# A change to a kernel

A Trainium2 kernel in raw Bass. Each change is traced through the code before it is run; then its result is given, and at the end why.

## The inputs

From the reference program:

~~~python
kernel_name = 'mk_dlrm_tower_d1_rec_r8_524a89'
~~~

The reference program's inputs, by name, type and shape:

~~~text
dense_ctx: float32 [512, 16]
ids: int32 [512, 39]
tbl_0: float32 [1250, 16]
tbl_1: float32 [1250, 16]
tbl_2: float32 [125000, 16]
tbl_3: float32 [1250, 16]
tbl_4: float32 [1250, 16]
tbl_5: float32 [125000, 16]
tbl_6: float32 [125000, 16]
tbl_7: float32 [12500, 16]
tbl_8: float32 [125000, 16]
tbl_9: float32 [1000, 16]
tbl_10: float32 [1000, 16]
tbl_11: float32 [125000, 16]
tbl_12: float32 [1000, 16]
tbl_13: float32 [1250, 16]
tbl_14: float32 [1000, 16]
tbl_15: float32 [12500, 16]
tbl_16: float32 [1250, 16]
tbl_17: float32 [125000, 16]
tbl_18: float32 [1000, 16]
tbl_19: float32 [12500, 16]
tbl_20: float32 [12500, 16]
tbl_21: float32 [12500, 16]
tbl_22: float32 [1000, 16]
tbl_23: float32 [12500, 16]
tbl_24: float32 [12500, 16]
tbl_25: float32 [1000, 16]
tbl_26: float32 [12500, 16]
tbl_27: float32 [1000, 16]
tbl_28: float32 [125000, 16]
tbl_29: float32 [1000, 16]
tbl_30: float32 [1000, 16]
tbl_31: float32 [1250, 16]
tbl_32: float32 [1000, 16]
tbl_33: float32 [1250, 16]
tbl_34: float32 [12500, 16]
tbl_35: float32 [1250, 16]
tbl_36: float32 [1250, 16]
tbl_37: float32 [1000, 16]
tbl_38: float32 [12500, 16]
W_top1: float32 [400, 512]
b_top1: float32 [512]
W_top2: float32 [512, 256]
b_top2: float32 [256]
W_top3: float32 [256, 1]
L0_rec_w0: float32 [1521, 128]
L0_rec_w1: float32 [4992, 128]
L0_rec_w2: float32 [4992, 128]
L0_rec_b0: float32 [128]
L0_rec_b1: float32 [128]
L0_rec_b2: float32 [128]
~~~

## The kernel

This version passes the check below.

~~~python
import concourse.bass as bass
import numpy as np
from concourse import mybir
from contextlib import ExitStack
FIELDS = 39
EMB = 16
BATCH = 512
UNITS = 128
TOP1, TOP2 = 512, 256
CB = 32
CHUNKS = BATCH // CB
ROWS = CB * EMB
COLS = 128
TILES = ROWS // COLS
GATHERS = 10
SLOT_FIELDS = 128 // CB
LAST_SLOTS = FIELDS * CB - (GATHERS - 1) * 128
OFFSETS = (FIELDS + 1) // 2
PER_TILE = 128 // FIELDS
PAIR_TILES = -(-OFFSETS // PER_TILE)
PAIR_ROWS = PER_TILE * FIELDS
LAST_PAIR_ROWS = (OFFSETS - PER_TILE * (PAIR_TILES - 1)) * FIELDS
PAIR_OFFSETS = list(range(1, OFFSETS)) + [0]
PAIR_GROUPS = [[0, 1], [2, 3], [4, 5], [6]]
NP = len(PAIR_GROUPS)
SCRATCH_FIELDS = FIELDS + 5 * SLOT_FIELDS
DMA_SCRATCH = 4096
PER_BANK = 4
A_BANKS = 4
BANKS = -(-FIELDS // PER_BANK)
D_BANKS = BANKS - A_BANKS
A_FIELDS = A_BANKS * PER_BANK
D_FIELDS = FIELDS - A_FIELDS
A_RING, D_RING = 2, 3
SUMS = 4
PATTERN = ["D", "A", "D", "D", "A", "D", "A", "D", "D", "A"]
JOBS = []
for _it in range(CHUNKS + 1):
    JOBS += [(1, _it, _q) for _q in range(TILES)] if _it < CHUNKS else []
    JOBS += [(2, _it - 1, _q) for _q in range(TILES)] if _it else []
NJ = len(JOBS)
JOB_AT = {j: n for n, j in enumerate(JOBS)}
def step_at(it, q):
    return JOB_AT[(1, it, q) if q < TILES else (2, it - 1, q - TILES)]
FINISHES = [(0, 0, None, None), (0, 1, (1, 1), (1, 16)), (1, 0, (step_at(1, 0), 3), (step_at(1, 1), 3))]
for _it in range(1, CHUNKS + 1):
    if _it >= 2:
        _q = 0 if _it < CHUNKS else TILES
        FINISHES.append((2, _it - 2, (step_at(_it, _q), 3), (step_at(_it, _q + 1), 3)))
    if _it < CHUNKS - 1:
        FINISHES.append((0, _it + 1, (step_at(_it, 3), 3), (step_at(_it, 4), 3)))
    if _it < CHUNKS:
        FINISHES.append((1, _it, (step_at(_it, 4), 3), (step_at(_it, 5), 3)))
FINISHES.append((2, CHUNKS - 1, None, None))
FINISH_NO = {(k, c): f for f, (k, c, _, _) in enumerate(FINISHES)}
NORMS = [([(0, 0)], None, None, None), ([(0, 1)], (2, 0), (2, 0), (2, 4)),
         ([(1, 0)], (step_at(1, 1), 7), (step_at(1, 1), 3), (step_at(1, 2), 2))]
for _it in range(1, CHUNKS + 1):
    _items = [(0, _it + 1)] if _it < CHUNKS - 1 else []
    _items += [(1, _it)] if _it < CHUNKS else []
    _items += [(2, _it - 2)] if _it >= 2 else []
    NORMS.append((_items, (step_at(_it, 5), 7), (step_at(_it, 5), 3), (step_at(_it, 6), 2)))
NORMS.append(([(2, CHUNKS - 1)], None, None, None))
NORM_NO = {item: b for b, (items, _, _, _) in enumerate(NORMS) for item in items}
PAIRS_AT, PAIR_MATMULS_AT = {}, {}
for _c in range(1, CHUNKS):
    _it = _c - 1
    if _it == 0:
        _made = [(0, 3), (0, 8), (0, 13), (0, 18)]
        _summed = {(1, 0): [0, 1, 2, 3, 4, 5, 6]}
    else:
        _first = (step_at(_it, 0), 5) if _it == 1 else (step_at(_it - 1, 7), 12)
        _made = [_first, (step_at(_it, 0), 12), (step_at(_it, 1), 12), (step_at(_it, 2), 12)]
        _summed = {(step_at(_it, 1), 1): [0], (step_at(_it, 1), 4): [1], (step_at(_it, 1), 8): [2],
                   (step_at(_it, 2), 1): [3], (step_at(_it, 2), 4): [4], (step_at(_it, 2), 8): [5],
                   (step_at(_it, 3), 1): [6]}
    PAIRS_AT.update({at: (_c, p) for p, at in enumerate(_made)})
    PAIR_MATMULS_AT.update({at: (_c, tiles) for at, tiles in _summed.items()})
TURNS_AT = {((0, 8) if _c == 1 else (step_at(_c - 1, 3), 2)): _c for _c in range(1, CHUNKS)}
TURN_COPIES_AT = {((1, 0) if _c == 1 else (step_at(_c - 1, 3), 1)): _c for _c in range(1, CHUNKS)}
W2_PARTS = [(0, 7), (7, 14), (14, 21), (21, 27), (27, 33), (33, 39)]
W1_PARTS = [(0, 16), (16, 28), (28, 39)]
FEATURE_AT = [0, BATCH, 2 * BATCH + CB]
def cin_kernel(nc, idx_in, base_in, table, ctx_t, w0a, w0b, w1, w2, b0, b1, b2,
               w_top1, b_top1, w_top2, b_top2, w_top3, out):
    f32, f32r, i32 = mybir.dt.float32, mybir.dt.float32r, mybir.dt.int32
    ALU, ACT, AX = mybir.AluOpType, mybir.ActivationFunctionType, mybir.AxisListType
    F32_MAX = float(np.finfo(np.float32).max)
    scratch = nc.dram_tensor("x_scratch", [CHUNKS, SCRATCH_FIELDS * CB, EMB], f32, kind="Internal").ap()
    with ExitStack() as ctx:
        def sb(name, shape, dt=f32):
            return ctx.enter_context(nc.sbuf_tensor(name, shape, dt))
        def pb(name):
            return ctx.enter_context(nc.psum_tensor(name, [128, 512], f32))
        def sem(name):
            return ctx.enter_context(nc.semaphore(name))
        ids_sb = sb("ids_sb", [128, CHUNKS * GATHERS], i32)
        base_sb = sb("base_sb", [128, GATHERS], i32)
        idx = sb("idx", [128, 2, GATHERS], i32)
        gathered = sb("gathered", [128, 2, GATHERS, EMB])
        x_pairs = sb("x_pairs", [128, PAIR_TILES + 1, ROWS])
        x_rot = x_pairs[:, 0:PAIR_TILES, :]
        x_rep = x_pairs[:, PAIR_TILES, :]
        z0 = sb("z0", [128, PAIR_TILES, ROWS])
        w0_sb = sb("w0_sb", [128, PAIR_TILES, UNITS])
        w0b_sb = sb("w0b_sb", [128, PAIR_TILES, UNITS])
        ones = sb("ones", [128, 128])
        identity = sb("identity", [128, 128])
        w_raw = {k: sb(f"w{k}_raw", [128, FIELDS, UNITS]) for k in (1, 2)}
        w_hi = {k: sb(f"w{k}_hi", [128, FIELDS, UNITS], f32r) for k in (1, 2)}
        w_lo = {k: sb(f"w{k}_lo", [128, FIELDS, UNITS], f32r) for k in (1, 2)}
        t = sb("t", [128, 3, ROWS])
        squares = sb("squares", [128, ROWS])
        dsum = sb("dsum", [128, 3, CB])
        ssq = sb("ssq", [128, 3, CB])
        root = sb("root", [128, 3, CB])
        r = sb("r", [128, 3, CB])
        h = sb("h", [128, FEATURE_AT[2] + BATCH])
        prev = sb("prev", [128, 2, ROWS])
        prev_hi = {k: sb(f"prev{k}_hi", [128, 2, ROWS], f32r) for k in (1, 2)}
        prev_lo = {k: sb(f"prev{k}_lo", [128, 2, ROWS], f32r) for k in (1, 2)}
        x_col = sb("x_col", [128, 3, TILES, FIELDS + 1])
        sums = sb("sums", [128, SUMS, PER_BANK, UNITS])
        scaled = sb("scaled", [128, A_BANKS - 1, PER_BANK, UNITS])
        bias = sb("bias", [128, 3])
        top3_sb = sb("top3_sb", [128, TOP2 // 128])
        btop1_sb = sb("btop1_sb", [128, TOP1 // 128])
        btop2_sb = sb("btop2_sb", [128, TOP2 // 128])
        y_sb = sb("y_sb", [1, BATCH])
        top1_sb = w_raw[1][:, 0:12, :].rearrange("p (k a) u -> p k (a u)", k=3)
        top1c_sb = w_raw[1][0:EMB, 12:16, :].rearrange("p a u -> p (a u)")
        ctx_sb = w_raw[1][0:EMB, 16:20, :].rearrange("p a u -> p (a u)")
        top2_sb = w_raw[1][:, 20:28, :].rearrange("p (k a) u -> p k (a u)", k=TOP1 // 128)
        h1 = w_raw[2][:, 0:16, :].rearrange("p (k a) u -> p k (a u)", k=TOP1 // 128)
        h2 = w_raw[2][:, 16:24, :].rearrange("p (k a) u -> p k (a u)", k=TOP2 // 128)
        bank_a = [pb(f"bank_a{n}") for n in range(A_RING)]
        bank_d = [pb(f"bank_d{n}") for n in range(D_RING)]
        acc0 = pb("acc0")
        turned = pb("turned")
        small = pb("small")
        norm2 = small[:, 0:3 * CB]
        x_turned = small[:, 3 * CB:3 * CB + TILES * (FIELDS + 1)]
        ids_loaded = sem("ids_loaded")
        idx_made = sem("idx_made")
        gather_done = sem("gather_done")
        scratch_stored = sem("scratch_stored")
        pairs_loaded = [sem(f"pairs_loaded{p}") for p in range(NP)]
        w0_loaded = sem("w0_loaded")
        w0_folded = sem("w0_folded")
        bias_loaded = sem("bias_loaded")
        w_loaded = {k: sem(f"w{k}_loaded") for k in (1, 2)}
        w_hi_made = {k: sem(f"w{k}_hi_made") for k in (1, 2)}
        w_lo_made = {k: sem(f"w{k}_lo_made") for k in (1, 2)}
        ones_made = sem("ones_made")
        identity_made = sem("identity_made")
        pairs_made = sem("pairs_made")
        pairs_summed = sem("pairs_summed")
        x_turn_done = sem("x_turn_done")
        x_col_made = sem("x_col_made")
        a_ready = sem("a_ready")
        a_scaled = sem("a_scaled")
        a_added = sem("a_added")
        d_ready = sem("d_ready")
        d_added = sem("d_added")
        merged = sem("merged")
        turn_done = sem("turn_done")
        biased = sem("biased")
        squared = sem("squared")
        values_summed = sem("values_summed")
        squares_summed = sem("squares_summed")
        norm_done = sem("norm_done")
        root_done = sem("root_done")
        r_step = sem("r_step")
        h_ready = sem("h_ready")
        prev_made = {k: sem(f"prev{k}_made") for k in (1, 2)}
        prev_hi_made = {k: sem(f"prev{k}_hi_made") for k in (1, 2)}
        prev_lo_made = {k: sem(f"prev{k}_lo_made") for k in (1, 2)}
        top_loaded = sem("top_loaded")
        top_bias_loaded = sem("top_bias_loaded")
        h1_ps = sem("h1_ps")
        h1_done = sem("h1_done")
        h2_ps = sem("h2_ps")
        h2_done = sem("h2_done")
        y_ps = sem("y_ps")
        y_done = sem("y_done")
        y_stored = sem("y_stored")
        PAIR_LOADS = [sum(PER_TILE * g[0] + kk < OFFSETS for kk in range(PER_TILE)) + (PER_TILE if g[0] == 0 else 0)
                      for g in PAIR_GROUPS]
        R_STEPS = 4
        def d_fields_of(d):
            return min(PER_BANK, D_FIELDS - d * PER_BANK)
        def d_count(n, d):
            return n * D_FIELDS + min(PER_BANK * (d + 1), D_FIELDS)
        def x_of(c, q, m):
            return x_col[:, c % 3, q, m:m + 1]
        def bdim(ap):
            return ap.rearrange("p (b e) -> p b e", e=EMB)
        def feature_columns(items):
            k, c = items[0]
            first = h[:, FEATURE_AT[k] + c * CB:FEATURE_AT[k] + (c + 1) * CB]
            ats = [FEATURE_AT[k] + c * CB for k, c in items]
            steps = {b - a for a, b in zip(ats, ats[1:])} or {CB}
            assert len(steps) == 1
            return bass.AP(first.tensor, first.offset, [first.ap[0], [steps.pop(), len(items)], [1, CB]])
        block = ctx.enter_context(nc.Block())
        @block.gpsimd
        def _(pool):
            def make_rows(c):
                nc.gpsimd.tensor_tensor(out=idx[:, c % 2, :], in0=ids_sb[:, c * GATHERS:(c + 1) * GATHERS],
                                        in1=base_sb[:, :], op=ALU.add).then_inc(idx_made, 1)
            def start_chunk(c):
                if c >= 1:
                    pool.wait_ge(gather_done, c * 16 * GATHERS)
                if c >= 2:
                    pool.wait_ge(scratch_stored, (c - 1) * 48)
                pool.wait_ge(idx_made, c + 1)
                if c + 1 < CHUNKS:
                    make_rows(c + 1)
            def gather(c, j):
                n = 128 if j < GATHERS - 1 else LAST_SLOTS
                nc.gpsimd.indirect_dma_start(
                    out=gathered[0:n, c % 2, j, :], out_offset=None, in_=table[:, :],
                    in_offset=bass.IndirectOffsetOnAxis(ap=idx[0:n, c % 2, j:j + 1], axis=0)
                ).then_inc(gather_done, 16)
            def add_bank(n, a):
                pool.wait_ge(a_scaled, A_BANKS * n + a + 1)
                if a > 1:
                    pool.wait_ge(a_added, A_BANKS * n + a - 1)
                nc.gpsimd.tensor_tensor(out=sums[:, n % SUMS, :, :], in0=sums[:, n % SUMS, :, :],
                                        in1=scaled[:, a - 1, :, :], op=ALU.add).then_inc(a_added, 1)
            def halve(n):
                pool.wait_ge(a_added, A_BANKS * n + A_BANKS - 1)
                nc.gpsimd.tensor_tensor(out=sums[:, n % SUMS, 0:2, :], in0=sums[:, n % SUMS, 0:2, :],
                                        in1=sums[:, n % SUMS, 2:4, :], op=ALU.add).then_inc(a_added, 1)
            def low(k, c):
                pool.wait_ge(prev_hi_made[k], c + 1)
                nc.gpsimd.tensor_tensor(out=prev_lo[k][:, c % 2, :], in0=prev[:, k - 1, :],
                                        in1=prev_hi[k][:, c % 2, :].bitcast(f32),
                                        op=ALU.subtract).then_inc(prev_lo_made[k], 1)
            pool.wait_ge(ids_loaded, 32)
            make_rows(0)
            start_chunk(0)
            for j in range(GATHERS):
                gather(0, j)
            nc.gpsimd.memset(ones[:, :], 1.0).then_inc(ones_made, 1)
            pool.wait_ge(ones_made, 1)
            nc.gpsimd.affine_select(out=identity[:, :], in_=ones[:, :], pattern=[[-1, 128]], base=0,
                                    channel_multiplier=1, compare_op=ALU.is_equal,
                                    fill=0.0).then_inc(identity_made, 1)
            start_chunk(1)
            for j in range(GATHERS):
                gather(1, j)
            low(1, 0)
            for a in range(1, A_BANKS):
                add_bank(0, a)
            halve(0)
            for n in range(NJ):
                k, c, q = JOBS[n]
                it, place = (c, q) if k == 1 else (c + 1, q + TILES)
                lows = [(k + 1, c) for items, _, _, at in NORMS if at and at[0] == n for k, c in items if k < 2]
                per_step = 3 if it == 0 else 2
                first = place * per_step if it + 2 < CHUNKS else GATHERS
                if it + 2 < CHUNKS and place == 0:
                    start_chunk(it + 2)
                for a in range(1, A_BANKS):
                    if n + 1 < NJ:
                        add_bank(n + 1, a)
                    if a <= per_step and first + a - 1 < GATHERS:
                        gather(it + 2, first + a - 1)
                    if a == A_BANKS - 1 and lows:
                        low(*lows[0])
                if n + 1 < NJ:
                    halve(n + 1)
                for item in lows[1:]:
                    low(*item)
        @block.sync
        def _(sp):
            def store_chunk(c):
                g = gathered[:, c % 2, :, :]
                dst = scratch[c, :, :]
                full = (GATHERS - 1) * 128
                sp.wait_ge(gather_done, (c + 1) * 16 * GATHERS)
                sp.dma_start(dst[0:full, :].rearrange("(j p) e -> p j e", p=128),
                             g[:, 0:GATHERS - 1, :]).then_inc(scratch_stored, 16)
                sp.dma_start(dst[full:full + LAST_SLOTS, :].rearrange("(j p) e -> p j e", p=LAST_SLOTS),
                             g[0:LAST_SLOTS, GATHERS - 1:GATHERS, :]).then_inc(scratch_stored, 16)
                sp.dma_start(dst[FIELDS * CB:SCRATCH_FIELDS * CB, :].rearrange("(j p) e -> p j e", p=128),
                             g[:, 0:5, :]).then_inc(scratch_stored, 16)
            def load_pairs(c, p):
                rows = scratch[c, :, :].rearrange("(m b) e -> m (b e)", b=CB)
                tiles = PAIR_GROUPS[p]
                for kk in range(PER_TILE):
                    at = slice(kk * FIELDS, (kk + 1) * FIELDS)
                    if p == 0:
                        sp.dma_start(x_rep[at, :], rows[0:FIELDS, :]).then_inc(pairs_loaded[p], 16)
                    offsets = [PAIR_OFFSETS[PER_TILE * i + kk] for i in tiles if PER_TILE * i + kk < OFFSETS]
                    if offsets:
                        first = rows[offsets[0]:offsets[0] + FIELDS, :]
                        window = bass.AP(first.tensor, first.offset,
                                         [[ROWS, FIELDS], [PER_TILE * ROWS, len(offsets)], [1, ROWS]])
                        sp.dma_start(x_rot[at, tiles[0]:tiles[0] + len(offsets), :],
                                     window).then_inc(pairs_loaded[p], 16)
            sp.dma_start(ids_sb[:, :], idx_in).then_inc(ids_loaded, 16)
            sp.dma_start(base_sb[:, :], base_in).then_inc(ids_loaded, 16)
            store_chunk(0)
            for c in range(CHUNKS):
                sp.wait_ge(scratch_stored, (c + 1) * 48)
                if c:
                    sp.wait_ge(pairs_made, c * NP)
                    sp.wait_ge(x_turn_done, c)
                for p in range(NP):
                    load_pairs(c, p)
                if c + 1 < CHUNKS:
                    store_chunk(c + 1)
                if c == 2:
                    sp.wait_ge(w_lo_made[1], len(W1_PARTS))
                    sp.wait_ge(w_lo_made[2], len(W2_PARTS))
                    sp.dma_start(top1c_sb, w_top1[3 * 128:3 * 128 + EMB, :]).then_inc(top_loaded, 16)
                    sp.dma_start(ctx_sb, ctx_t).then_inc(top_loaded, 16)
                    sp.dma_start(top1_sb, w_top1[0:3 * 128, :].rearrange("(k p) n -> p k n", p=128)
                                 ).then_inc(top_loaded, 16)
                    sp.dma_start(top2_sb, w_top2.rearrange("(k p) n -> p k n", p=128)).then_inc(top_loaded, 16)
            sp.wait_ge(y_done, 1)
            sp.dma_start(out, y_sb[:, :]).then_inc(y_stored, 16)
            sp.wait_ge(y_stored, 16)
        @block.scalar
        def _(act):
            def split_high(k, part, lo, hi):
                act.wait_ge(w_loaded[k], 16 * (part + 1))
                nc.scalar.activation(w_hi[k][:, lo:hi, :], w_raw[k][:, lo:hi, :], ACT.Copy).then_inc(w_hi_made[k], 1)
            def scale_bank(n, a):
                k, c, q = JOBS[n]
                at = A_BANKS * n + a
                act.wait_ge(a_ready, at + 1)
                if a == 0:
                    if n >= SUMS:
                        act.wait_ge(turn_done, n - SUMS + 1)
                    to = sums[:, n % SUMS, :, :]
                else:
                    if n >= 1:
                        act.wait_ge(a_added, A_BANKS * (n - 1) + a)
                    to = scaled[:, a - 1, :, :]
                for i in range(PER_BANK):
                    op = nc.scalar.activation(to[:, i, :], bank_a[at % A_RING][:, i * UNITS:(i + 1) * UNITS], ACT.Copy,
                                              scale=x_of(c, q, a * PER_BANK + i))
                op.then_inc(a_scaled, 1)
            def copy_x(c):
                act.wait_ge(x_turn_done, c + 1)
                if c >= 3:
                    act.wait_ge(d_added, d_count(JOB_AT[2, c - 3, TILES - 1], D_BANKS - 1))
                nc.scalar.activation(x_col[:, c % 3, :, :], x_turned.rearrange("p (q m) -> p q m", m=FIELDS + 1),
                                     ACT.Copy).then_inc(x_col_made, 1)
            def finish(k, c):
                f = FINISH_NO[k, c]
                if k == 0:
                    act.wait_ge(pairs_summed, c + 1)
                else:
                    act.wait_ge(turn_done, JOB_AT[k, c, TILES - 1] + 1)
                ps = acc0 if k == 0 else turned
                if c:
                    if k < 2:
                        act.wait_ge(prev_made[k + 1], c)
                    else:
                        act.wait_ge(values_summed, FINISH_NO[k, c - 1] + 1)
                nc.scalar.activation(t[:, k, :], ps[:, :], ACT.Identity, bias=bias[:, k:k + 1]).then_inc(biased, 1)
                if f:
                    act.wait_ge(squares_summed, f)
                nc.scalar.activation(squares[:, :], ps[:, :], ACT.Square, bias=bias[:, k:k + 1]).then_inc(squared, 1)
            def roots(b):
                ks = [k for k, _ in NORMS[b][0]]
                act.wait_ge(norm_done, b + 1)
                if b:
                    act.wait_ge(r_step, b * R_STEPS)
                nc.scalar.activation(root[:, ks[0]:ks[-1] + 1, :],
                                     norm2[:, ks[0] * CB:(ks[-1] + 1) * CB].rearrange("p (k b) -> p k b", b=CB),
                                     ACT.Sqrt).then_inc(root_done, 1)
            def high(k, c):
                act.wait_ge(prev_made[k], c + 1)
                nc.scalar.activation(prev_hi[k][:, c % 2, :], prev[:, k - 1, :],
                                     ACT.Copy).then_inc(prev_hi_made[k], 1)
            act.dma_start(w0_sb[0:PAIR_ROWS, :, :], w0a).then_inc(w0_loaded, 16)
            act.dma_start(w0b_sb[0:PAIR_ROWS, :, :], w0b).then_inc(w0_loaded, 16)
            for k, b in enumerate((b0, b1, b2)):
                act.dma_start(bias[:, k:k + 1], b).then_inc(bias_loaded, 16)
            for part, (lo, hi) in enumerate(W1_PARTS):
                if part:
                    act.wait_ge(w_loaded[1], 16 * part)
                act.dma_start(w_raw[1][:, lo:hi, :], w1[:, lo:hi, :]).then_inc(w_loaded[1], 16)
            for part, (lo, hi) in enumerate(W1_PARTS):
                split_high(1, part, lo, hi)
            act.wait_ge(pairs_loaded[NP - 1], PAIR_LOADS[NP - 1] * 16)
            act.dma_start(top3_sb[:, :], w_top3).then_inc(top_bias_loaded, 16)
            act.dma_start(btop1_sb[:, :], b_top1).then_inc(top_bias_loaded, 16)
            act.dma_start(btop2_sb[:, :], b_top2).then_inc(top_bias_loaded, 16)
            act.dma_start(w_raw[2][:, 0:W2_PARTS[0][1], :], w2[:, 0:W2_PARTS[0][1], :]).then_inc(w_loaded[2], 16)
            act.wait_ge(bias_loaded, 48)
            copy_x(0)
            finish(0, 0)
            roots(0)
            high(1, 0)
            for a in range(A_BANKS):
                scale_bank(0, a)
            for n in range(NJ):
                highs = [(k + 1, c) for items, _, _, at in NORMS if at and at[0] == n for k, c in items if k < 2]
                if n < len(W2_PARTS):
                    lo, hi = W2_PARTS[n]
                    split_high(2, n, lo, hi)
                    if n + 1 < len(W2_PARTS):
                        lo, hi = W2_PARTS[n + 1]
                        act.dma_start(w_raw[2][:, lo:hi, :], w2[:, lo:hi, :]).then_inc(w_loaded[2], 16)
                for a in range(A_BANKS):
                    if n + 1 < NJ:
                        scale_bank(n + 1, a)
                    if (n, a) in TURN_COPIES_AT:
                        copy_x(TURN_COPIES_AT[n, a])
                    for b, (_, _, at, _) in enumerate(NORMS):
                        if at == (n, a):
                            roots(b)
                    for k, c, at, _ in FINISHES:
                        if at == (n, a):
                            finish(k, c)
                    if a >= 2 and a - 2 < len(highs):
                        high(*highs[a - 2])
            finish(2, CHUNKS - 1)
            roots(len(NORMS) - 1)
            act.wait_ge(top_bias_loaded, 3 * 16)
            tops = [acc0, bank_a[0], bank_a[1], bank_d[0]]
            for n in range(TOP1 // 128):
                act.wait_ge(h1_ps, n + 1)
                nc.scalar.activation(h1[:, n, :], tops[n][:, :], ACT.Relu,
                                     bias=btop1_sb[:, n:n + 1]).then_inc(h1_done, 1)
            for n in range(TOP2 // 128):
                act.wait_ge(h2_ps, n + 1)
                nc.scalar.activation(h2[:, n, :], bank_d[1 + n][:, :], ACT.Relu,
                                     bias=btop2_sb[:, n:n + 1]).then_inc(h2_done, 1)
            act.wait_ge(y_ps, 1)
            nc.scalar.copy(y_sb[:, :], turned[0:1, :]).then_inc(y_done, 1)
        @block.tensor
        def _(pe):
            def three_terms(bank, k, c, q, m, count):
                at = slice(q * COLS, (q + 1) * COLS)
                lo, hi = prev_lo[k][:, c % 2, at], prev_hi[k][:, c % 2, at]
                to = bank[:, 0:count * UNITS]
                w_h = w_hi[k][:, m:m + count, :].rearrange("p m u -> p (m u)")
                w_l = w_lo[k][:, m:m + count, :].rearrange("p m u -> p (m u)")
                nc.tensor.matmul(to, lo, w_h, start=True, stop=False)
                nc.tensor.matmul(to, hi, w_l, start=False, stop=False)
                return nc.tensor.matmul(to, hi, w_h, start=False, stop=True)
            def bank_for_act(n, a):
                k, c, q = JOBS[n]
                at = A_BANKS * n + a
                if n == 0:
                    m = a * PER_BANK
                    pe.wait_ge(w_lo_made[1], 1 + sum(m >= lo for lo, _ in W1_PARTS[1:]))
                if (k, c, q) == (2, 0, 0) and a == 0:
                    pe.wait_ge(w_lo_made[2], len(W2_PARTS))
                if q == 0 and a == 0:
                    pe.wait_ge(prev_lo_made[k], c + 1)
                if at >= A_RING:
                    pe.wait_ge(a_scaled, at - A_RING + 1)
                three_terms(bank_a[at % A_RING], k, c, q, a * PER_BANK, PER_BANK).then_inc(a_ready, 1)
            def bank_for_dve(n, d):
                k, c, q = JOBS[n]
                at = D_BANKS * n + d
                if n == 0:
                    pe.wait_ge(w_lo_made[1], len(W1_PARTS))
                if at >= D_RING:
                    pe.wait_ge(d_added, d_count(*divmod(at - D_RING, D_BANKS)))
                three_terms(bank_d[at % D_RING], k, c, q, A_FIELDS + d * PER_BANK,
                            d_fields_of(d)).then_inc(d_ready, 1)
            def turn_sums(n):
                k, c, q = JOBS[n]
                pe.wait_ge(merged, n + 1)
                if q == 0 and n >= TILES:
                    k, c, _ = JOBS[n - 1]
                    pe.wait_ge(squared, FINISH_NO[k, c] + 1)
                nc.tensor.transpose(turned[:, q * COLS:(q + 1) * COLS], sums[:, n % SUMS, 0, :],
                                    identity[:, :]).then_inc(turn_done, 1)
            def turn_x(c):
                pe.wait_ge(pairs_loaded[0], (c + 1) * PAIR_LOADS[0] * 16)
                if c:
                    pe.wait_ge(x_col_made, c)
                if begun["norms"]:
                    pe.wait_ge(r_step, begun["norms"] * R_STEPS)
                begun["turns"] += 1
                for q in range(TILES):
                    op = nc.tensor.transpose(x_turned[:, q * (FIELDS + 1):(q + 1) * (FIELDS + 1)],
                                             x_rep[0:FIELDS + 1, q * COLS:(q + 1) * COLS],
                                             identity[0:FIELDS + 1, 0:FIELDS + 1])
                op.then_inc(x_turn_done, 1)
            def pair_matmul(c, tile):
                group = [p for p in range(NP) if tile in PAIR_GROUPS[p]][0]
                if tile == 0 and c:
                    pe.wait_ge(squared, FINISH_NO[0, c - 1] + 1)
                if tile == PAIR_GROUPS[group][0]:
                    pe.wait_ge(pairs_made, c * NP + group + 1)
                rows = LAST_PAIR_ROWS if tile == PAIR_TILES - 1 else PAIR_ROWS
                mm = nc.tensor.matmul(acc0[:, :], w0_sb[0:rows, tile, :], z0[0:rows, tile, :],
                                      start=(tile == 0), stop=(tile == PAIR_TILES - 1))
                if tile == PAIR_TILES - 1:
                    mm.then_inc(pairs_summed, 1)
            def norms(b):
                items = NORMS[b][0]
                ks = [k for k, _ in items]
                pe.wait_ge(squares_summed, max(FINISH_NO[item] for item in items) + 1)
                if b:
                    pe.wait_ge(r_step, b * R_STEPS)
                pe.wait_ge(x_col_made, begun["turns"])
                begun["norms"] += 1
                nc.tensor.matmul(norm2[:, ks[0] * CB:(ks[-1] + 1) * CB], ones[:, :],
                                 ssq[:, ks[0]:ks[-1] + 1, :].rearrange("p k b -> p (k b)"),
                                 start=True, stop=True).then_inc(norm_done, 1)
            begun = {"turns": 0, "norms": 0}
            pe.wait_ge(identity_made, 1)
            turn_x(0)
            pe.wait_ge(w0_folded, 2)
            for tile in range(PAIR_TILES):
                pair_matmul(0, tile)
            norms(0)
            for a in range(A_BANKS):
                bank_for_act(0, a)
            for n in range(NJ):
                d = a = 0
                for place, whose in enumerate(PATTERN):
                    if whose == "D":
                        bank_for_dve(n, d)
                        d += 1
                    else:
                        if n + 1 < NJ:
                            bank_for_act(n + 1, a)
                        a += 1
                    if place == 5 and n:
                        turn_sums(n - 1)
                    if (n, place) in TURNS_AT:
                        turn_x(TURNS_AT[n, place])
                    if (n, place) in PAIR_MATMULS_AT:
                        c, tiles = PAIR_MATMULS_AT[n, place]
                        for tile in tiles:
                            pair_matmul(c, tile)
                    for b, (_, at, _, _) in enumerate(NORMS):
                        if at == (n, place):
                            norms(b)
            N1, N2 = TOP1 // 128, TOP2 // 128
            tops = [acc0, bank_a[0], bank_a[1], bank_d[0]]
            feats = [(top1c_sb, ctx_sb)] + \
                    [(top1_sb[:, k, :], h[:, FEATURE_AT[k]:FEATURE_AT[k] + BATCH]) for k in range(3)]
            def top1(n, k):
                w, x = feats[k]
                return nc.tensor.matmul(tops[n][:, :], w[:, n * 128:(n + 1) * 128], x, start=(k == 0), stop=(k == 3))
            pe.wait_ge(top_loaded, 4 * 16)
            pe.wait_ge(h_ready, len(NORMS) - 2)
            pe.wait_ge(a_scaled, A_BANKS * NJ)
            pe.wait_ge(squared, FINISH_NO[0, CHUNKS - 1] + 1)
            for n in range(2):
                for k in range(3):
                    top1(n, k)
            turn_sums(NJ - 1)
            for k in range(3):
                top1(2, k)
            norms(len(NORMS) - 1)
            pe.wait_ge(d_added, NJ * D_FIELDS)
            for k in range(3):
                top1(3, k)
            pe.wait_ge(h_ready, len(NORMS))
            for n in range(N1):
                top1(n, 3).then_inc(h1_ps, 1)
            pe.wait_ge(top_bias_loaded, 3 * 16)
            for k in range(N1):
                pe.wait_ge(h1_done, k + 1)
                for n in range(N2):
                    mm = nc.tensor.matmul(bank_d[1 + n][:, :], top2_sb[:, k, n * 128:(n + 1) * 128], h1[:, k, :],
                                          start=(k == 0), stop=(k == N1 - 1))
                    if k == N1 - 1:
                        mm.then_inc(h2_ps, 1)
            for k in range(N2):
                pe.wait_ge(h2_done, k + 1)
                mm = nc.tensor.matmul(turned[0:1, :], top3_sb[:, k:k + 1], h2[:, k, :],
                                      start=(k == 0), stop=(k == N2 - 1))
            mm.then_inc(y_ps, 1)
        @block.vector
        def _(dve):
            def split_low(k, part, lo, hi):
                dve.wait_ge(w_hi_made[k], part + 1)
                nc.vector.tensor_tensor(out=w_lo[k][:, lo:hi, :], in0=w_raw[k][:, lo:hi, :],
                                        in1=w_hi[k][:, lo:hi, :].bitcast(f32),
                                        op=ALU.subtract).then_inc(w_lo_made[k], 1)
            def make_pairs(c, p):
                tiles = PAIR_GROUPS[p]
                count = len(tiles)
                dve.wait_ge(pairs_loaded[p], (c + 1) * (PAIR_LOADS[p] * 16))
                if c and p == 0:
                    dve.wait_ge(pairs_summed, c)
                rows = LAST_PAIR_ROWS if tiles[-1] == PAIR_TILES - 1 else PAIR_ROWS
                nc.vector.tensor_tensor(out=z0[0:rows, tiles[0]:tiles[0] + count, :],
                                        in0=x_rep[0:rows, :].unsqueeze(1).to_broadcast([rows, count, ROWS]),
                                        in1=x_rot[0:rows, tiles[0]:tiles[0] + count, :],
                                        op=ALU.mult).then_inc(pairs_made, 1)
            def add_field(n, u):
                k, c, q = JOBS[n]
                d, i = divmod(u, PER_BANK)
                at = n * D_FIELDS + u
                if i == 0:
                    dve.wait_ge(d_ready, D_BANKS * n + d + 1)
                if u < 2:
                    dve.wait_ge(a_added, A_BANKS * (n + 1))
                else:
                    dve.wait_ge(d_added, at - 1)
                total = sums[:, n % SUMS, u % 2, :]
                nc.vector.scalar_tensor_tensor(
                    out=total, in0=bank_d[(D_BANKS * n + d) % D_RING][:, i * UNITS:(i + 1) * UNITS],
                    scalar=x_of(c, q, A_FIELDS + u), in1=total, op0=ALU.mult, op1=ALU.add).then_inc(d_added, 1)
            def merge(n):
                dve.wait_ge(d_added, (n + 1) * D_FIELDS)
                nc.vector.tensor_tensor(out=sums[:, n % SUMS, 0, :], in0=sums[:, n % SUMS, 0, :],
                                        in1=sums[:, n % SUMS, 1, :], op=ALU.add).then_inc(merged, 1)
            def sum_values(k, c):
                dve.wait_ge(biased, FINISH_NO[k, c] + 1)
                nc.vector.tensor_reduce(dsum[:, k, :], bdim(t[:, k, :]), AX.X, ALU.add).then_inc(values_summed, 1)
            def sum_squares(k, c):
                dve.wait_ge(squared, FINISH_NO[k, c] + 1)
                nc.vector.tensor_reduce(ssq[:, k, :], bdim(squares[:, :]), AX.X, ALU.add).then_inc(squares_summed, 1)
            def span_of(b):
                ks = [k for k, _ in NORMS[b][0]]
                return slice(ks[0], ks[-1] + 1)
            def reciprocal_step(b, step):
                s = span_of(b)
                if step == 0:
                    dve.wait_ge(root_done, b + 1)
                    nc.vector.reciprocal(r[:, s, :], root[:, s, :]).then_inc(r_step, 1)
                    return
                dve.wait_ge(r_step, b * R_STEPS + step)
                if step == 1:
                    sq = norm2[:, s.start * CB:s.stop * CB].rearrange("p (k b) -> p k b", b=CB)
                    nc.vector.scalar_tensor_tensor(out=root[:, s, :], in0=sq, scalar=F32_MAX, in1=r[:, s, :],
                                                   op0=ALU.min, op1=ALU.mult).then_inc(r_step, 1)
                if step == 2:
                    nc.vector.scalar_tensor_tensor(out=root[:, s, :], in0=root[:, s, :], scalar=-0.5, in1=r[:, s, :],
                                                   op0=ALU.mult, op1=ALU.mult).then_inc(r_step, 1)
                if step == 3:
                    nc.vector.scalar_tensor_tensor(out=r[:, s, :], in0=root[:, s, :], scalar=1.5, in1=r[:, s, :],
                                                   op0=ALU.add, op1=ALU.mult).then_inc(r_step, 1)
            def features(b):
                s = span_of(b)
                dve.wait_ge(r_step, (b + 1) * R_STEPS)
                dve.wait_ge(values_summed, max(FINISH_NO[item] for item in NORMS[b][0]) + 1)
                nc.vector.tensor_tensor(out=feature_columns(NORMS[b][0]), in0=r[:, s, :], in1=dsum[:, s, :],
                                        op=ALU.mult).then_inc(h_ready, 1)
            def make_prev(b, k, c):
                dve.wait_ge(r_step, (b + 1) * R_STEPS)
                if c:
                    dve.wait_ge(prev_lo_made[k], c)
                if c >= 2:
                    dve.wait_ge(d_ready, D_BANKS * (JOB_AT[k, c - 2, TILES - 1] + 1))
                nc.vector.tensor_tensor(out=bdim(prev[:, k - 1, :]), in0=bdim(t[:, k - 1, :]),
                                        in1=r[:, k - 1, :].unsqueeze(2).to_broadcast([128, CB, EMB]),
                                        op=ALU.mult).then_inc(prev_made[k], 1)
            dve.wait_ge(w0_loaded, 32)
            full = slice(0, PAIR_TILES - 1)
            nc.vector.tensor_tensor(out=w0_sb[0:PAIR_ROWS, full, :], in0=w0_sb[0:PAIR_ROWS, full, :],
                                    in1=w0b_sb[0:PAIR_ROWS, full, :], op=ALU.add).then_inc(w0_folded, 1)
            last = PAIR_TILES - 1
            nc.vector.tensor_tensor(out=w0_sb[0:FIELDS, last, :], in0=w0_sb[0:FIELDS, last, :],
                                    in1=w0b_sb[0:FIELDS, last, :], op=ALU.add).then_inc(w0_folded, 1)
            for part, (lo, hi) in enumerate(W1_PARTS):
                split_low(1, part, lo, hi)
            for p in range(NP):
                make_pairs(0, p)
            sum_values(0, 0)
            sum_squares(0, 0)
            for step in range(R_STEPS):
                reciprocal_step(0, step)
            make_prev(0, 1, 0)
            features(0)
            for n in range(NJ):
                for u in range(D_FIELDS):
                    add_field(n, u)
                    if u == 1 and n:
                        merge(n - 1)
                    for b, (items, _, _, at) in enumerate(NORMS):
                        if at and at[0] == n:
                            since = u - at[1]
                            if since in (0, 1, 2, 3):
                                reciprocal_step(b, since)
                            prevs = [(k + 1, c) for k, c in items if k < 2]
                            if since in (4, 6) and since // 2 - 2 < len(prevs):
                                make_prev(b, *prevs[since // 2 - 2])
                            if since == 5:
                                features(b)
                    for k, c, _, at in FINISHES:
                        if at == (n, u):
                            sum_values(k, c)
                        if at and at == (n, u - 3):
                            sum_squares(k, c)
                    if (n, u) in PAIRS_AT:
                        make_pairs(*PAIRS_AT[n, u])
                    if u == 20 and n < len(W2_PARTS):
                        split_low(2, n, *W2_PARTS[n])
            merge(NJ - 1)
            sum_values(2, CHUNKS - 1)
            sum_squares(2, CHUNKS - 1)
            for step in range(R_STEPS):
                reciprocal_step(len(NORMS) - 1, step)
            features(len(NORMS) - 1)
def kernel(**inputs):
    import concourse.bacc as bacc
    from concourse.bass_utils import run_bass_kernel_spmd
    def lay(a):
        return np.ascontiguousarray(a)
    tables = [np.asarray(inputs[f"tbl_{f}"]) for f in range(FIELDS)]
    starts = np.concatenate([[0], np.cumsum([a.shape[0] for a in tables])])[:FIELDS].astype(np.int32)
    slot_fields = GATHERS * SLOT_FIELDS
    def slots(a):
        a = a.reshape(CHUNKS, CB, FIELDS).transpose(0, 2, 1)
        a = np.concatenate([a, np.zeros((CHUNKS, slot_fields - FIELDS, CB), a.dtype)], axis=1)
        a = a.reshape(CHUNKS, GATHERS, SLOT_FIELDS * CB)
        return lay(a.transpose(2, 0, 1).reshape(128, CHUNKS * GATHERS))
    order_a = np.zeros((PAIR_ROWS, PAIR_TILES), np.int64)
    order_b = np.zeros((PAIR_ROWS, PAIR_TILES), np.int64)
    for n, k in enumerate(PAIR_OFFSETS):
        for i in range(FIELDS):
            j = (i + k) % FIELDS
            at = (n % PER_TILE * FIELDS + i, n // PER_TILE)
            order_a[at], order_b[at] = i * FIELDS + j, j * FIELDS + i
    w0 = np.asarray(inputs["L0_rec_w0"])
    def units_first(w):
        return lay(w.reshape(FIELDS, UNITS, UNITS).transpose(1, 0, 2))
    arrays = {
        "ids": slots(np.asarray(inputs["ids"])),
        "bases": lay(slots(np.broadcast_to(starts, (BATCH, FIELDS)))[:, 0:GATHERS]),
        "table": lay(np.concatenate(tables, axis=0)),
        "ctx_t": lay(np.asarray(inputs["dense_ctx"]).T),
        "w0a": lay(w0[order_a]),
        "w0b": lay(w0[order_b]),
        "w1": units_first(np.asarray(inputs["L0_rec_w1"])),
        "w2": units_first(np.asarray(inputs["L0_rec_w2"])),
        "b0": lay(np.asarray(inputs["L0_rec_b0"]).reshape(UNITS, 1)),
        "b1": lay(np.asarray(inputs["L0_rec_b1"]).reshape(UNITS, 1)),
        "b2": lay(np.asarray(inputs["L0_rec_b2"]).reshape(UNITS, 1)),
        "w_top1": lay(inputs["W_top1"]),
        "b_top1": lay(np.asarray(inputs["b_top1"]).reshape(TOP1 // 128, 128).T),
        "w_top2": lay(inputs["W_top2"]),
        "b_top2": lay(np.asarray(inputs["b_top2"]).reshape(TOP2 // 128, 128).T),
        "w_top3": lay(np.asarray(inputs["W_top3"]).reshape(TOP2 // 128, 128).T),
    }
    nc = bacc.Bacc("TRN2", target_bir_lowering=False, num_devices=1, dynamic_dma_scratch_size=DMA_SCRATCH)
    args = [nc.dram_tensor(f"in_{name}", a.shape, mybir.dt.from_np(a.dtype), kind="ExternalInput").ap()
            for name, a in arrays.items()]
    args.append(nc.dram_tensor("scores", (1, BATCH), mybir.dt.float32, kind="ExternalOutput").ap())
    cin_kernel(nc, *args)
    got = run_bass_kernel_spmd(nc, [{f"in_{name}": a for name, a in arrays.items()}], core_ids=[0])
    return got.results[0]["scores"].reshape(BATCH, 1)
~~~

## The check

Each version is built for the chip and then run in the instruction-level simulator with its race detector on. The run must end, and the outputs must be finite and agree with the reference within bounds. A version can fail by a data race, a semaphore race, a deadlock, NaN or inf, wrong values, a read of memory that it has not written, or a refusal by the build. The simulator fills memory that was never written with NaN and refuses most reads of bytes that still belong to an earlier tile. The race detector takes semaphore waits and drains, with what follows from them, as order. Queue order serves between TensorE's matmuls and transposes, except in the row-tile case below; on another engine it does not order a compute instruction's write after an earlier compute instruction's read, whatever the distance. It also counts as data races, when nothing orders them, two engines on one PSUM bank and 32-partition quadrant, reads included; two matmuls from different row tiles of one tiling mode into one bank and quadrant; and two Pool instructions in which different Q7 cores both read or both write the same 16 partitions, the cores being counted from each operand's start partition. A wait on an engine's compute instruction covers its earlier compute instructions. Most reads of SBUF or PSUM bytes last written under another tensor's name are refused, padding included.

## Change 1, to the kernel above

~~~diff
--- before.py
+++ after.py
@@ -32,7 +32,8 @@
 A_FIELDS = A_BANKS * PER_BANK
 D_FIELDS = FIELDS - A_FIELDS
 A_RING, D_RING = 2, 3
-SUMS = 4
+SUMS = 5
+LEAD = 6
 PATTERN = ["D", "A", "D", "D", "A", "D", "A", "D", "D", "A"]
 JOBS = []
 for _it in range(CHUNKS + 1):
@@ -42,42 +43,51 @@
 JOB_AT = {j: n for n, j in enumerate(JOBS)}
 def step_at(it, q):
     return JOB_AT[(1, it, q) if q < TILES else (2, it - 1, q - TILES)]
-FINISHES = [(0, 0, None, None), (0, 1, (1, 1), (1, 16)), (1, 0, (step_at(1, 0), 3), (step_at(1, 1), 3))]
+FINISHES = [(0, 0, None, None), (0, 1, (1, 0), (1, 5)), (1, 0, (step_at(1, 0), 3), (step_at(1, 1), 3))]
 for _it in range(1, CHUNKS + 1):
     if _it >= 2:
         _q = 0 if _it < CHUNKS else TILES
         FINISHES.append((2, _it - 2, (step_at(_it, _q), 3), (step_at(_it, _q + 1), 3)))
     if _it < CHUNKS - 1:
-        FINISHES.append((0, _it + 1, (step_at(_it, 3), 3), (step_at(_it, 4), 3)))
+        FINISHES.append((0, _it + 1, (step_at(_it, 3), 0), (step_at(_it, 3), 14)))
     if _it < CHUNKS:
         FINISHES.append((1, _it, (step_at(_it, 4), 3), (step_at(_it, 5), 3)))
 FINISHES.append((2, CHUNKS - 1, None, None))
 FINISH_NO = {(k, c): f for f, (k, c, _, _) in enumerate(FINISHES)}
-NORMS = [([(0, 0)], None, None, None), ([(0, 1)], (2, 0), (2, 0), (2, 4)),
+NORMS = [([(0, 0)], None, None, None), ([(0, 1)], (1, 6), (1, 2), (1, 16)),
          ([(1, 0)], (step_at(1, 1), 7), (step_at(1, 1), 3), (step_at(1, 2), 2))]
 for _it in range(1, CHUNKS + 1):
-    _items = [(0, _it + 1)] if _it < CHUNKS - 1 else []
-    _items += [(1, _it)] if _it < CHUNKS else []
+    if _it < CHUNKS - 1:
+        NORMS.append(([(0, _it + 1)], (step_at(_it, 4), 1), (step_at(_it, 4), 0), (step_at(_it, 4), 6)))
+    _items = [(1, _it)] if _it < CHUNKS else []
     _items += [(2, _it - 2)] if _it >= 2 else []
     NORMS.append((_items, (step_at(_it, 5), 7), (step_at(_it, 5), 3), (step_at(_it, 6), 2)))
 NORMS.append(([(2, CHUNKS - 1)], None, None, None))
+HALVES_AT = {}
+for _b, (_items, _, _, _at) in enumerate(NORMS):
+    for _k, _c in _items:
+        if _at and _k < 2:
+            if _c == (1 if _k == 0 else 0):
+                HALVES_AT[_k + 1, _c] = (2, 0) if _k == 0 else (step_at(1, 2), 1)
+            else:
+                HALVES_AT[_k + 1, _c] = (step_at(_c - 1, 5), 0) if _k == 0 else (step_at(_c, 6), 1)
 NORM_NO = {item: b for b, (items, _, _, _) in enumerate(NORMS) for item in items}
 PAIRS_AT, PAIR_MATMULS_AT = {}, {}
 for _c in range(1, CHUNKS):
     _it = _c - 1
     if _it == 0:
-        _made = [(0, 3), (0, 8), (0, 13), (0, 18)]
-        _summed = {(1, 0): [0, 1, 2, 3, 4, 5, 6]}
+        _made = [(0, 1), (0, 6), (0, 11), (0, 16)]
+        _summed = {(0, 5): [0, 1], (0, 7): [2, 3], (0, 9): [4, 5], (1, 0): [6]}
     else:
-        _first = (step_at(_it, 0), 5) if _it == 1 else (step_at(_it - 1, 7), 12)
-        _made = [_first, (step_at(_it, 0), 12), (step_at(_it, 1), 12), (step_at(_it, 2), 12)]
-        _summed = {(step_at(_it, 1), 1): [0], (step_at(_it, 1), 4): [1], (step_at(_it, 1), 8): [2],
-                   (step_at(_it, 2), 1): [3], (step_at(_it, 2), 4): [4], (step_at(_it, 2), 8): [5],
-                   (step_at(_it, 3), 1): [6]}
+        _first = (step_at(_it, 0), 2) if _it == 1 else (step_at(_it - 1, 7), 12)
+        _made = [_first, (step_at(_it, 0), 12), (step_at(_it, 1), 12), (step_at(_it, 2), 5)]
+        _summed = {(step_at(_it, 0), 5): [0], (step_at(_it, 0), 8): [1], (step_at(_it, 1), 1): [2],
+                   (step_at(_it, 1), 4): [3], (step_at(_it, 2), 1): [4], (step_at(_it, 2), 4): [5],
+                   (step_at(_it, 2), 8): [6]}
     PAIRS_AT.update({at: (_c, p) for p, at in enumerate(_made)})
     PAIR_MATMULS_AT.update({at: (_c, tiles) for at, tiles in _summed.items()})
-TURNS_AT = {((0, 8) if _c == 1 else (step_at(_c - 1, 3), 2)): _c for _c in range(1, CHUNKS)}
-TURN_COPIES_AT = {((1, 0) if _c == 1 else (step_at(_c - 1, 3), 1)): _c for _c in range(1, CHUNKS)}
+TURNS_AT = {((0, 4) if _c == 1 else (step_at(_c - 1, 3), 2)): _c for _c in range(1, CHUNKS)}
+TURN_COPIES_AT = {((0, 2) if _c == 1 else (step_at(_c - 1, 3), 1)): _c for _c in range(1, CHUNKS)}
 W2_PARTS = [(0, 7), (7, 14), (14, 21), (21, 27), (27, 33), (33, 39)]
 W1_PARTS = [(0, 16), (16, 28), (28, 39)]
 FEATURE_AT = [0, BATCH, 2 * BATCH + CB]
@@ -222,12 +232,17 @@
                     out=gathered[0:n, c % 2, j, :], out_offset=None, in_=table[:, :],
                     in_offset=bass.IndirectOffsetOnAxis(ap=idx[0:n, c % 2, j:j + 1], axis=0)
                 ).then_inc(gather_done, 16)
-            def add_bank(n, a):
-                pool.wait_ge(a_scaled, A_BANKS * n + a + 1)
+            def add_bank(at):
+                n, a = divmod(at, A_BANKS)
+                if n >= NJ or a == 0:
+                    return
+                pool.wait_ge(a_scaled, at + 1)
                 if a > 1:
                     pool.wait_ge(a_added, A_BANKS * n + a - 1)
                 nc.gpsimd.tensor_tensor(out=sums[:, n % SUMS, :, :], in0=sums[:, n % SUMS, :, :],
                                         in1=scaled[:, a - 1, :, :], op=ALU.add).then_inc(a_added, 1)
+                if a == A_BANKS - 1:
+                    halve(n)
             def halve(n):
                 pool.wait_ge(a_added, A_BANKS * n + A_BANKS - 1)
                 nc.gpsimd.tensor_tensor(out=sums[:, n % SUMS, 0:2, :], in0=sums[:, n % SUMS, 0:2, :],
@@ -251,28 +266,22 @@
             for j in range(GATHERS):
                 gather(1, j)
             low(1, 0)
-            for a in range(1, A_BANKS):
-                add_bank(0, a)
-            halve(0)
+            for at in range(LEAD):
+                add_bank(at)
             for n in range(NJ):
                 k, c, q = JOBS[n]
                 it, place = (c, q) if k == 1 else (c + 1, q + TILES)
-                lows = [(k + 1, c) for items, _, _, at in NORMS if at and at[0] == n for k, c in items if k < 2]
                 per_step = 3 if it == 0 else 2
                 first = place * per_step if it + 2 < CHUNKS else GATHERS
                 if it + 2 < CHUNKS and place == 0:
                     start_chunk(it + 2)
-                for a in range(1, A_BANKS):
-                    if n + 1 < NJ:
-                        add_bank(n + 1, a)
-                    if a <= per_step and first + a - 1 < GATHERS:
+                for a in range(A_BANKS):
+                    add_bank(A_BANKS * n + LEAD + a)
+                    if 1 <= a <= per_step and first + a - 1 < GATHERS:
                         gather(it + 2, first + a - 1)
-                    if a == A_BANKS - 1 and lows:
-                        low(*lows[0])
-                if n + 1 < NJ:
-                    halve(n + 1)
-                for item in lows[1:]:
-                    low(*item)
+                    for item, at in HALVES_AT.items():
+                        if at == (n, a):
+                            low(*item)
         @block.sync
         def _(sp):
             def store_chunk(c):
@@ -328,9 +337,11 @@
             def split_high(k, part, lo, hi):
                 act.wait_ge(w_loaded[k], 16 * (part + 1))
                 nc.scalar.activation(w_hi[k][:, lo:hi, :], w_raw[k][:, lo:hi, :], ACT.Copy).then_inc(w_hi_made[k], 1)
-            def scale_bank(n, a):
+            def scale_bank(at):
+                n, a = divmod(at, A_BANKS)
+                if n >= NJ:
+                    return
                 k, c, q = JOBS[n]
-                at = A_BANKS * n + a
                 act.wait_ge(a_ready, at + 1)
                 if a == 0:
                     if n >= SUMS:
@@ -398,10 +409,9 @@
             finish(0, 0)
             roots(0)
             high(1, 0)
-            for a in range(A_BANKS):
-                scale_bank(0, a)
+            for at in range(LEAD):
+                scale_bank(at)
             for n in range(NJ):
-                highs = [(k + 1, c) for items, _, _, at in NORMS if at and at[0] == n for k, c in items if k < 2]
                 if n < len(W2_PARTS):
                     lo, hi = W2_PARTS[n]
                     split_high(2, n, lo, hi)
@@ -409,8 +419,7 @@
                         lo, hi = W2_PARTS[n + 1]
                         act.dma_start(w_raw[2][:, lo:hi, :], w2[:, lo:hi, :]).then_inc(w_loaded[2], 16)
                 for a in range(A_BANKS):
-                    if n + 1 < NJ:
-                        scale_bank(n + 1, a)
+                    scale_bank(A_BANKS * n + LEAD + a)
                     if (n, a) in TURN_COPIES_AT:
                         copy_x(TURN_COPIES_AT[n, a])
                     for b, (_, _, at, _) in enumerate(NORMS):
@@ -419,8 +428,9 @@
                     for k, c, at, _ in FINISHES:
                         if at == (n, a):
                             finish(k, c)
-                    if a >= 2 and a - 2 < len(highs):
-                        high(*highs[a - 2])
+                    for item, at in HALVES_AT.items():
+                        if at == (n, a):
+                            high(*item)
             finish(2, CHUNKS - 1)
             roots(len(NORMS) - 1)
             act.wait_ge(top_bias_loaded, 3 * 16)
@@ -446,9 +456,11 @@
                 nc.tensor.matmul(to, lo, w_h, start=True, stop=False)
                 nc.tensor.matmul(to, hi, w_l, start=False, stop=False)
                 return nc.tensor.matmul(to, hi, w_h, start=False, stop=True)
-            def bank_for_act(n, a):
+            def bank_for_act(at):
+                n, a = divmod(at, A_BANKS)
+                if n >= NJ:
+                    return
                 k, c, q = JOBS[n]
-                at = A_BANKS * n + a
                 if n == 0:
                     m = a * PER_BANK
                     pe.wait_ge(w_lo_made[1], 1 + sum(m >= lo for lo, _ in W1_PARTS[1:]))
@@ -517,8 +529,8 @@
             for tile in range(PAIR_TILES):
                 pair_matmul(0, tile)
             norms(0)
-            for a in range(A_BANKS):
-                bank_for_act(0, a)
+            for at in range(LEAD):
+                bank_for_act(at)
             for n in range(NJ):
                 d = a = 0
                 for place, whose in enumerate(PATTERN):
@@ -526,8 +538,7 @@
                         bank_for_dve(n, d)
                         d += 1
                     else:
-                        if n + 1 < NJ:
-                            bank_for_act(n + 1, a)
+                        bank_for_act(A_BANKS * n + LEAD + a)
                         a += 1
                     if place == 5 and n:
                         turn_sums(n - 1)
~~~

### Trace

1. Hunks in order.
- `SUMS` 4→5 and new `LEAD = 6`: `sums` gains a slot, and A banks run 6 ahead instead of 4.
- `FINISHES`: (0,1) moves to ACT (1,0), DVE (1,5); (0,it+1) moves to ACT (step 3,0), DVE (step 3,14).
- `NORMS`: (0,1) is earlier; (0,it+1) gets its own batch at step 4. New `HALVES_AT` places `high` and `low`.
- `_made`, `_summed`, `TURNS_AT`, `TURN_COPIES_AT` are earlier: `z0`, `acc0`, `x_turned`, `x_col`.
- Pool: `add_bank(at)` calls `halve`; the loop runs a=0..3; `low` is placed by `HALVES_AT`.
- ACT: `scale_bank(at)`; `high` is placed by `HALVES_AT`.
- PE: `bank_for_act(at)`.

2. Space. Per partition: ids 640, `gathered` 1280, `x_pairs` 16384, `z0` 14336, w0 pair 7168, ones and identity 1024, six weight tensors 6×19968 = 119808, `t` 6144, `squares` 2048, four statistics 1536, `h` 6272, `prev` 4096, hi/lo 16384, `x_col` 1920, `sums` 10240, `scaled` 6144, `y_sb` 2048, about 170 small. The total is about 217,640. The Trainium skill, "SBUF — State Buffer", gives 224 KiB active; less the 4096 scratch that is 225,280. About 7.5 KiB stay free.

3. Numbering. Jobs 0–3 are (1,0,q), 4–7 (1,1,q), 8–11 (2,0,q), 12–15 (1,2,q). So step_at(it,q) = 8it−4+q, NJ = 128, D_FIELDS = 23. In trip n, slot a handles at = 4n+6+a: a=0,1 give job n+1 banks 2,3, and a=2,3 give job n+2 banks 0,1. PE's A places are 1, 4, 6, 9. The last bank, 511, falls in trip 126, a=1, so `a_scaled` still reaches 512.

4. Counts. `a_added` still rises in the order a1, a2, a3, halve per job, so `4(n-1)+a`, `4n+a-1` and `4(n+1)` keep their meaning. `scale_bank` for job m=n+2 at a==0 waits `turn_done >= m-4`, which is turn_sums(n−3), issued in PE trip n−2. That is also the last reader of slot m%5.

5. Prologue. Banks 4 and 5 are job 1 (1,0,1), which needs `prev_hi[1]` and `prev_lo[1]` slot 0 and `x_col` slot 0. TensorE first waits for `w_lo_made[1]` ≥3 in `bank_for_dve(0,0)`, but banks 4 and 5 use fields 0–7, part 0, already waited at bank 0. `scale_bank(5)` waits `a_added` ≥1, Pool's add_bank(1), which follows low(1,0). No cycle forms.

6. Chunk changes: are the halves ready in time?
- Job 4 (1,1,0) bank 0 is PE trip 2 place 6 and needs `prev_lo_made[1]` ≥2. The chain runs: matmuls up to PE (1,0); finish ACT (1,0); `sum_squares` DVE (1,8); norms PE (1,6); roots ACT (1,2); reciprocal DVE (1,16–19); `make_prev` (1,20); high and low at (2,0). DVE (1,8) needs D bank 2, PE place 3, before place 6. DVE (1,20) needs D bank 5, place 8. ACT (2,0) needs only PE (2,1).
- Job 8 (2,0,0) bank 0 is PE (6,6). finish(1,0) at ACT (4,3) needs turn_sums(3) at PE (4,5). Squares DVE (5,6), norms PE (5,7), roots ACT (5,3), `make_prev` DVE (6,6), needing D bank 1 at place 2. high at ACT (6,1) needs PE (6,4). Closed. `w_lo_made[2]` ≥6 comes at DVE (5,20).
- Job 12 (1,2,0) bank 0 is PE (10,6); high(1,2) is at (9,0). finish(0,2) ACT (7,0), squares DVE (7,17), norms PE (8,1), roots ACT (8,0), `make_prev` DVE (8,10).
- Job 16 (2,1,0) bank 0 is PE (14,6); high(2,1) is at step_at(1,6) = job 10.
Later chunks shift by 8.

7. Order of `FINISHES` against the counts. ACT: (0,1)@1, (1,0)@4, (0,2)@7, (1,1)@8, (2,0)@12, (0,3)@15, rising. DVE squares: (1,8), (5,6), (7,17), (9,6), (13,6). `finish` waits `squares_summed >= f`: (0,2) at ACT (7,0) needs DVE (5,6); (1,1) at ACT (8,3) needs DVE (7,17). `NORMS` positions on PE are (1,6), (5,7), (8,1), (9,7), (16,1), rising on all three engines. For it=16, steps 5 and 6 are jobs 125 and 126, with items [(2,14)] only.

8. `t` reuse. finish(0,2) waits `prev_made[1]` ≥2, from DVE (1,20); finish(0,3) at ACT (15,0) needs DVE (8,10). finish(1,1) at (8,3) needs `prev_made[2]` ≥1, from DVE (6,6). All come earlier.

9. `ssq`, `r`, `dsum` on DVE: does each new write follow its earlier reader?
- `ssq[:,k]`: the earlier `norms` read is covered by `root_done` through `norm_done`.
- `r[:,0]` is written by reciprocal step 0 at (8,6) and was read by `make_prev` (1,20) and `features` (1,21). Later `add_field` waits on `d_added` cover earlier DVE instructions. Batch (1,1) writes `r[:,1]` at (10,2) after reads at (6,6–7), covered the same way.
- `dsum` is similarly many waits apart.

10. The `small` bank. turn_x(2) at PE (7,2) waits `r_step` for 3 batches, DVE (6,5). `copy_x` ACT (7,1) reads it. norms at PE (8,1) waits `x_col_made >= turns`. roots (8,0) follows `norm_done`. norms (9,7) waits `r_step` ≥16, DVE (8,9). turn_x(1) at PE (0,4) waits `r_step` ≥4; `copy_x(1)` is at ACT (0,2), after PE (0,6), and before job 4's scales in trip 2.

11. `x_col` slot reuse. copy_x(3) at ACT (15,1) waits `d_added` for job 11. ACT's own reads of slot 0 for job 11 are covered, since DVE's add_field(11,0) waited `a_added` ≥48, which follows `a_scaled`. copy_x(2) at (7,1) precedes job 12's first scale at (10,2).

12. Pairs.
- c=1: made at DVE (0,1), (0,6), (0,11), (0,16); summed at PE (0,5), (0,7), (0,9), (1,0). u=11 needs D bank 2 (place 3) and u=16 needs D bank 4 (place 7, issued before the matmuls at 7). Closed.
- c=2: made (4,2), (4,12), (5,12), (6,5); summed (4,5), (4,8), (5,1), (5,4), (6,1), (6,4), (6,8). u=12 needs D bank 3, place 5. DVE (6,5) lies between reciprocal steps, and the `r_step` chain is clear.
- Loads for c=2 need `x_turn_done` ≥2, `pairs_made` ≥8 and the gathers of chunk 2 in Pool trips 0–3: with per_step 3, a=1..3 give ten gathers. Gather 9 is at Pool (3,1), behind add_bank(19), which needs no pairs of chunk 2.
- c=3: the first group is at DVE (11,12). Its loads need turn_x(2) at (7,2); the gathers finish in Pool trip 8.

13. `prev_hi` and `prev_lo` slots. make_prev waits `d_ready` through the last job of chunk c−2. PE's A banks of that job are issued earlier, so that wait covers them. `prev` is rewritten only after `prev_lo_made >= c`, and low itself follows high.

14. `turned`. turn_sums(n) with q==0 waits `squared` of the previous job's finish. turn_sums(4) at PE (5,5) needs ACT (4,3); turn_sums(8) at (9,5) needs ACT (8,3). ACT (4,3) needs PE (4,9), which is earlier.

15. Tail. `h_ready >= len(NORMS)-2` covers every batch up to [(1,15),(2,13)]; [(2,14)] and [(2,15)] remain for the full wait. PE trip 127 has no A banks. turn_sums(124) at (125,5) needs finish(1,15), which precedes it in iteration 15's placement: FINISHES puts (1,15) at step_at(15,4) = 120, waiting turn_sums(119) at PE (120,5). Job 123 is (2,14,3), so turn_sums(124) needs finish(2,14) at ACT (124,3), which waits turn_sums(123) at PE (124,5). Closed.

16. Forecast. No cycle, race or overflow turned up. The riskiest new access is job 8's first A bank at PE (6,6) reading `prev_lo[2]`, closed by `pe.wait_ge(prev_lo_made[k], c + 1)` with high and low at (6,1). A pass is expected.

Verdict before the run: it passes the check (chance of passing: 77 in 100).

### Result

The version passed the check. It also gave the right result on a Trainium2 chip.

## Why change 1 passed

A near version deadlocked:

~~~text
DeadlockException: Deadlock detected!
simulate(): machine quiescent with 7 timeline(s) still parked — deadlock:
  Core 0: PE waits for PL, PL waits for ACT, ACT waits for PE.
  Core 0: PE is stuck at I-11526 (EventSemaphore, just before kernel.py:456): prev2_lo_made (Sem143) is 15 and must be >= 16. PL I-1900 (TensorTensor, kernel.py:252) would add 1, but PL is stuck at it.
  Core 0: PL is stuck at I-1900 (TensorTensor, kernel.py:252): prev2_hi_made (Sem141) is 15 and must be >= 16. ACT I-5732 (Activation, kernel.py:390) would add 1, but comes 5 instructions after I-5726, where ACT is stuck.
[cut]
~~~

From that version to this one:

~~~diff
--- before.py
+++ after.py
@@ -71,5 +71,5 @@
                 HALVES_AT[_k + 1, _c] = (2, 0) if _k == 0 else (step_at(1, 2), 1)
             else:
-                HALVES_AT[_k + 1, _c] = (step_at(_c - 1, 5), 0) if _k == 0 else (step_at(_c, 6), 2)
+                HALVES_AT[_k + 1, _c] = (step_at(_c - 1, 5), 0) if _k == 0 else (step_at(_c, 6), 1)
 NORM_NO = {item: b for b, (items, _, _, _) in enumerate(NORMS) for item in items}
 PAIRS_AT, PAIR_MATMULS_AT = {}, {}
~~~

Job (2,15,0) is the tight place. `JOBS` has no layer-1 jobs at `_it == CHUNKS`, so it is job 124, not 128. With `LEAD = 6` its first A bank, at = 496 = 4·122+6+2, falls in trip 122, slot 2 (TensorE place 6). There TensorE waits `prev_lo_made[2]` ≥ 16. The halves also sit in trip 122, because `step_at(15, 6)` is 122.

In each slot ScalarE runs `scale_bank` before `high`. With `(step_at(_c, 6), 2)`, `scale_bank(496)` waits `a_ready` ≥ 497 from TensorE, TensorE waits for `low`, and `low` waits for the `high` queued behind that scale. The message shows this cycle: both semaphores are at 15 and need 16, and ACT I-5732 comes 5 instructions after I-5726, likely that scale.

With `(step_at(_c, 6), 1)`, `high` follows `scale_bank(495)`, which needs only TensorE place 4. `make_prev` at VectorE (122,6) needs the D bank of place 2, and `low` follows `add_bank(495)`. All of these precede place 6.

The rule comes from the code: the halves must be placed in a slot before the scale of the first bank that uses them. In layer 2, chunks 1 to 14 have four more trips of room; chunk 0 (job 8) is as tight as chunk 15. The kernel before the change ran `high` at slot 2 safely, because that bank came in trip 123.

The trace in hindsight. The pass was forecast without tracing the tightest place. Step 6 decided it and closed job 8, which has the same slot geometry, but extrapolated the rest.
- Step 3: "step_at(it,q) = 8it−4+q" holds for it = 1 to 15. For it = 16 it is 120+q, and for it = 0 it is q.
- Step 6: "Later chunks shift by 8" fails for (2,15,0). It is job 124, with bank 0 at TensorE (122,6), the same trip as its halves.
- Step 15: "turn_sums(124) at (125,5) needs finish(1,15)" is false. It needs finish(2,14), as the step later says.
- Step 12: "DVE (6,5) lies between reciprocal steps" is false, though harmless. The steps run at (6,2) to (6,5), and `make_pairs` at (6,5) follows the last of them.

Step 2 guessed that 4096 is the whole scratch reserve; the build accepted the 217,636 bytes.

To carry over. When the lead of a hand-scheduled pipeline grows, run the last iteration with real indices, since the job list can be shorter there. Check that each producer's slot comes before the same engine's wait on the bank that consumes it.
